# A change to a kernel

A Trainium2 kernel in raw Bass. Each change is traced through the code before it is run; then its result is given, and at the end why.

## The inputs

From the reference program:

~~~python
kernel_name = 'mk_seq_preln_d1_jaxref_r8_72a439'
_drawn_inputs = setup_inputs
def setup_inputs(seed: int=0):
    np.random.seed(seed)
    _w = jnp.asarray
    def _L0_attn_setup():
        import jax, jax.numpy as jnp
        import numpy as np
        B, N, D = (4, 512, 128)
        H, F = (16, 128)
        HD = D // H
        key = jax.random.key(seed)
        k1, k2, k3, k4, k5 = jax.random.split(key, 5)
        x = jax.random.normal(k1, (B, N, D), dtype=jnp.float32)
        W_qkv = jax.random.normal(k2, (3 * D, D), dtype=jnp.float32) * np.sqrt(2.0 / D)
        proj = jax.random.normal(k3, (H, HD, F), dtype=jnp.float32) / np.sqrt(HD)
        W_out = jax.random.normal(k4, (D, D), dtype=jnp.float32) * np.sqrt(2.0 / D)
        b_out = jnp.zeros((D,), dtype=jnp.float32)
        return {'x': x, 'W_qkv': W_qkv, 'proj': proj, 'W_out': W_out, 'b_out': b_out}
    _L0_attn_in = _L0_attn_setup()
    def _L0_ffn_setup():
        import jax, jax.numpy as jnp
        import numpy as np
        EMBED_DIM = 128
        HIDDEN_DIM = 512
        NUM_EXPERTS = 8
        TOP_K = 2
        key = jax.random.key(seed)
        ks = jax.random.split(key, 4)
        std1 = float(np.sqrt(2.0 / EMBED_DIM))
        std2 = float(np.sqrt(2.0 / HIDDEN_DIM))
        x = jax.random.normal(ks[0], (1, 256, EMBED_DIM), dtype=jnp.float32)
        w_router = jax.random.normal(ks[1], (EMBED_DIM, NUM_EXPERTS), dtype=jnp.float32) * 0.02
        w1 = jax.random.normal(ks[2], (NUM_EXPERTS, EMBED_DIM, HIDDEN_DIM), dtype=jnp.float32) * std1
        b1 = jnp.zeros((NUM_EXPERTS, HIDDEN_DIM), dtype=jnp.float32)
        w2 = jax.random.normal(ks[3], (NUM_EXPERTS, HIDDEN_DIM, EMBED_DIM), dtype=jnp.float32) * std2
        b2 = jnp.zeros((NUM_EXPERTS, EMBED_DIM), dtype=jnp.float32)
        return {'x': x, 'w_router': w_router, 'w1': w1, 'b1': b1, 'w2': w2, 'b2': b2}
    _L0_ffn_in = _L0_ffn_setup()
    _d = {'L0_attn_x': _L0_attn_in['x'], 'L0_attn_W_qkv': _L0_attn_in['W_qkv'], 'L0_attn_proj': _L0_attn_in['proj'], 'L0_attn_W_out': _L0_attn_in['W_out'], 'L0_attn_b_out': _L0_attn_in['b_out'], 'L0_ffn_w_router': _L0_ffn_in['w_router'], 'L0_ffn_w1': _L0_ffn_in['w1'], 'L0_ffn_b1': _L0_ffn_in['b1'], 'L0_ffn_w2': _L0_ffn_in['w2'], 'L0_ffn_b2': _L0_ffn_in['b2']}
    _x0 = _d['L0_attn_x']
    _d['L0_attn_x'] = jax.random.normal(jax.random.fold_in(jax.random.key(seed), 1), (8, 256, 128), dtype=_x0.dtype)
    del _x0
    return _d
def setup_inputs(seed=0):
    import zlib
    import numpy as np
    out = dict(_drawn_inputs(seed))
    spreads = {'L0_attn_b_out': (0.0, 0.1), 'L0_ffn_b1': (0.0, 0.377), 'L0_ffn_b2': (0.0, 0.378)}
    factors = {}
    for name, (base, spread) in spreads.items():
        noise = np.random.default_rng([zlib.crc32(name.encode()), seed]).standard_normal(out[name].shape)
        drawn = base * np.exp(spread * noise) if base else spread * noise
        out[name] = jnp.asarray(drawn.astype(out[name].dtype))
    for name, factor in factors.items():
        out[name] = (out[name] * factor).astype(out[name].dtype)
    return out
~~~

## The kernel

This version passes the check below. Parts that the changes do not touch are left out, as marked.

~~~python
import math
from contextlib import ExitStack
import concourse.bass as bass
from concourse import mybir
F32 = mybir.dt.float32
F32R = mybir.dt.float32r
U32 = mybir.dt.uint32
ALU = mybir.AluOpType
ACT = mybir.ActivationFunctionType
AX = mybir.AxisListType
P = 128
D = 128
B, N = 8, 256
T = B * N // P
TPB = N // P
H, HD, F = 16, 8, 128
G = 4
# ... lines 18 to 25 stand in the diff
E, HID = 8, 512
C = HID // P
GT = 512
TG = GT // P
NG = T * P // GT
EPS = 1e-5
# ... lines 32 to 34 left out
CONSTS = 6
def build(nc, x, wqkvT, proj3, woT, bout, wr, wcat, b1, b2, ident, expert_no, gates_dram, out):
    with ExitStack() as ctx:
        def sb(name, shape, dt=F32):
            return ctx.enter_context(nc.sbuf_tensor(name, shape, dt))
        def ps(name, shape):
            return ctx.enter_context(nc.psum_tensor(name, shape, F32))
        def sem(name):
            return ctx.enter_context(nc.semaphore(name))
        ident_s = sb("ident_s", [P, P])
# ... lines 45 to 49 left out
        w_raw = sb("w_raw", [P, 2, 2, HID])
        w_hi = sb("w_hi", [P, 2, E, HID], F32R)
        w_lo = sb("w_lo", [P, 2, E, HID], F32R)
        b1_s = sb("b1_s", [P, E, C])
        b2_s = sb("b2_s", [D, E])
        expert_no_s = sb("expert_no_s", [P, E])
        half_neg = sb("half_neg", [P, TC])
# ... lines 57 to 62 left out
        qk_hi = sb("qk_hi", [D, 2, T * P], F32R)
        qk_lo = sb("qk_lo", [D, 2, T * P], F32R)
        v_all = sb("v_all", [P, T, D])
        v_z = sb("v_z", [P, 2, TPB, H, 2 * SLOT])
        stack = sb("stack", [KS, 2, G, 2, N], F32R)
        exps = sb("exps", [P, RING, 512])
        feats = sb("feats", [P, FR, 512])
        xn = feats[:, 0:2, :].rearrange("p k (j d) -> p k j d", d=D)
        proj_raw = feats[0:KS - 1, 4:8, :].rearrange("p a n -> p (a n)")
        xnT = exps[:, 0:2, :]
        kvT = sb("kvT", [P, 2 * F])
        kv_z = sb("kv_z", [F, H, 2 * SLOT])
        atT = sb("atT", [P, 2 * N])
        rden = sb("rden", [P, TPB * H])
        attn = sb("attn", [P, TPB, D])
        attnT = sb("attnT", [D, N])
        stats2 = sb("stats2", [P, TPB, 6])
        mv2 = sb("mv2", [P, TPB, 2])
        rstd2 = sb("rstd2", [P, TPB])
        x1_cur = sb("x1_cur", [P, 2, TPB, D])
        xn2 = sb("xn2", [P, TPB, D])
        xn2T = v_all[:].rearrange("p t d -> p (t d)")
        lmax = sb("lmax", [P, T])
        lexp = sb("lexp", [P, T, E])
        lsum = sb("lsum", [P, T])
        probs = sb("probs", [P, T, E])
        top8 = sb("top8", [P, T, 8])
        topi = sb("topi", [P, T, 8], U32)
# ... lines 91 to 98 stand in the diff
        gate_w = exps[:, 0:2, :]
        gel_hi = qk_hi[:, 0, :].rearrange("p (a n) -> p a n", n=GT)
        gel_lo = qk_lo[:, 0, :].rearrange("p (a n) -> p a n", n=GT)
# ... lines 102 to 111 stand in the diff
        projw_in = sem("projw_in")
        gate_in = [sem("gate_in_even"), sem("gate_in_odd")]
        w_in = [sem("w_in_even"), sem("w_in_odd")]
        x_in = [sem("x_in_0"), sem("x_in_1"), sem("x_in_rest")]
        pool_set = sem("pool_set")
# ... lines 117 to 125 left out
        xnT_sb = sem("xnT_sb")
        qk_mm = sem("qk_mm")
        v_mm = sem("v_mm")
        hi_done = sem("hi_done")
        lo_done = sem("lo_done")
        v_done = sem("v_done")
        feat_mm = sem("feat_mm")
        exp_done = sem("exp_done")
        feat_done = sem("feat_done")
        feat_used = sem("feat_used")
        vz_done = sem("vz_done")
        kvT_sb = sem("kvT_sb")
        kvz_ps = sem("kvz_ps")
        kvz_sb = sem("kvz_sb")
        atT_sb = sem("atT_sb")
# ... lines 141 to 145 left out
        attnT_sb = sem("attnT_sb")
        y_mm = sem("y_mm")
        x1_done = sem("x1_done")
        x1_kept = sem("x1_kept")
        l2_stats = sem("l2_stats")
        l2_mv = sem("l2_mv")
        l2_veps = sem("l2_veps")
        l2_rstd = sem("l2_rstd")
        l2_xn = sem("l2_xn")
        xn2T_ps = sem("xn2T_ps")
        xn2T_sb = sem("xn2T_sb")
# ... lines 157 to 159 left out
        whi_done = sem("whi_done")
        wlo_done = sem("wlo_done")
# ... lines 162 to 164 left out
        shifted = sem("shifted")
# ... lines 166 to 173 left out
        down_mm = sem("down_mm")
        gated_done = sem("gated_done")
        acc_done = sem("acc_done")
# ... lines 177 to 201 stand in the diff
            with eng.Fori(2, NG) as g:
                body(g, True, True)
            body(NG, False, True)
        x1_v = x_all[:].rearrange("p (b j) d -> p b (j d)", j=TPB)
        xn2T_v = xn2T.rearrange("p (b n) -> p b n", n=N)
        block = ctx.enter_context(nc.Block())
        @block.sync
        def _(sp):
# ... lines 210 to 218 left out
            hi_v = qk_hi[:].bitcast(F32).rearrange("p s (b n) -> p s b n", n=N)
            lo_v = qk_lo[:].bitcast(F32).rearrange("p s (b n) -> p s b n", n=N)
            st = stack[:].bitcast(F32)
            def stack_batch(b, k, hi_rows, lo_rows):
                for g in range(G):
                    there = stack_first[g] if is_first(b) else stack_in[k]
                    rows = slice(32 * g, 32 * g + 32)
                    for at, src in ((0, hi_rows), (32, lo_rows), (64, hi_rows)):
                        sp.dma_start(st[at:at + 32, k, g, :, :], src[rows]).then_inc(there, 16)
            sp.dma_start(woT_s[:], woT).then_inc(consts_in, 16)
            sp.dma_start(bout_s[:], bout).then_inc(consts_in, 16)
            sp.dma_start(wr_s[:], wr).then_inc(consts_in, 16)
            sp.dma_start(expert_no_s[:], expert_no).then_inc(consts_in, 16)
            sp.dma_start(b1_s[:], b1).then_inc(consts_in, 16)
            sp.dma_start(b2_s[:], b2).then_inc(consts_in, 16)
            sp.wait_ge(hi_done, 1)
# ... lines 235 to 255 stand in the diff
                sp.wait_ge(gateT_sb, g + 1)
                if g:
                    sp.wait_ge(gate_out, 16 * g)
                sp.dma_start(gates_v[:, g, :], gate_T[:, g % 2, :]).then_inc(gate_out, 16)
            def body(g, units, tail):
                if is_first(g):
                    gates_out(0)
                if units:
                    sp.wait_ge(gate_out, g * 16 + 16)
                    sp.sem_inc(sp_met)
                for e in range(E if units else 4):
                    if units:
                        if not (isinstance(g, int) and g == 0 and e < 2):
                            sp.wait_ge(gated_done, g * E + (e - 1))
                            sp.sem_inc(sp_met)
                        sp.dma_start(gate_w[:, e % 2, :], gates_v[e:e + 1, g, :].to_broadcast((P, GT))
                                     ).then_inc(gate_in[e % 2], 16)
                    if is_first(g) and e >= 5:
                        gates_out(e - 4)
# ... lines 275 to 281 stand in the diff
        def _(pool):
            pool.memset(half_neg[:], -0.5).then_inc(pool_set, 1)
            pool.memset(euler[:], math.e).then_inc(pool_set, 1)
            pool.wait_ge(pool_set, 2)
# ... lines 286 to 289 left out
            for c in range(CH):
# ... lines 291 to 294 left out
                pool.wait_ge(pool_set, 1)
                pool.tensor_tensor(rstd[:, ts], rstd[:, ts], half_neg[:], ALU.pow).then_inc(ln_rstd, 1)
            pool.wait_ge(ln_rstd, CH)
            pool.memset(stack[96:97, 1].bitcast(F32).rearrange("p g s n -> p (g s n)"), 1.0).then_inc(ones_set, 1)
            pool.wait_ge(ones_set, 3)
            pool.memset(v_z[:], 0.0).then_inc(pool_set, 1)
            pool.memset(kv_z[:], 0.0).then_inc(pool_set, 1)
            pool.wait_ge(pool_set, 3)
            ones_at = v_z[:].rearrange("p k j (s l h) c -> p l (k j s) h c", s=2, l=2)
# ... lines 304 to 351 stand in the diff
                for e in range(1, n_experts):
                    n = 7 * g + (e - 1)
                    if is_first(g) and e == 3:
                        t0 = logits_at[1][0]
                        last = lexp[:, t0:T, :].rearrange("p t e -> p (t e)")
                        pool.wait_ge(shifted, 2)
                        pool.tensor_tensor(last, euler[:], last, ALU.pow).then_inc(lexp_done, 1)
                        x_lo_of(3)
                    pool.wait_ge(gated_done, g * E + (e + 1))
# ... lines 361 to 368 left out
        def _(dve):
# ... lines 370 to 375 left out
            def norm_of(c):
                dve.wait_ge(ln_rstd, c + 1)
                if c >= 2:
                    dve.wait_ge(xnT_ps, c - 1)
                for j in range(TC):
                    t = c * TC + j
                    dve.tensor_scalar(xn[:, c % 2, j, :], x_all[:, t, :], mv[:, t, 0:1], rstd[:, t:t + 1],
                                      ALU.subtract, ALU.mult).then_inc(ln_xn, 1)
# ... lines 384 to 403 left out
            dve.tensor_tensor(proj_st[64:96, :], proj_raw[64:96, :], proj_st[64:96, :].bitcast(F32),
                              ALU.subtract).then_inc(proj_split, 1)
            lo_of(2)
            lo_of(3)
# ... lines 408 to 419 stand in the diff
                dve.wait_ge(atok_ps, b + 1)
                dve.tensor_scalar(rden[:], by_head[:, :, HD], 1e-8, None, ALU.add).then_inc(den_done, 1)
            def rden_of(b):
                dve.wait_ge(den_done, b + 1)
                dve.reciprocal(rden[:], rden[:]).then_inc(rden_done, 1)
            def attn_of(b):
                dve.wait_ge(rden_done, b + 1)
                dve.tensor_tensor(attn[:].rearrange("p j (h d) -> p (j h) d", d=HD), by_head[:, :, 0:HD],
                                  rden[:].rearrange("p (t o) -> p t o", o=1).to_broadcast((P, TPB * H, HD)),
                                  ALU.mult).then_inc(attn_done, 1)
            def x1_of(b, k):
# ... lines 431 to 460 stand in the diff
                nonlocal step
                step += 1
                ins.then_inc(route, 1)
# ... lines 464 to 466 left out
            def shifted_of(r):
                t0, t1, bank = logits_at[r]
# ... lines 469 to 505 left out
            def body(g, units, tail):
                for u in range(UE):
# ... lines 508 to 526 left out
                    if units and c % 2 == 1:
# ... lines 528 to 535 left out
                        dve.tensor_tensor(gel_lo[:, c, :], gel[:, c, :], gel_hi[:, c, :].bitcast(F32),
                                          ALU.subtract).then_inc(glo_done, 1)
                    if u % C == 3 and (units or u == 3) and not (u == 3 and not tail):
                        q = (u - 7) // C
                        ee, n = q % E, g * E + q
                        dve.wait_ge(down_mm, g * UE + (C * q + C))
                        dve.wait_ge(gate_in[ee % 2], g * (16 * E // 2) + 16 * (q // 2 + 1))
                        if ee == 0:
                            if tail:
                                dve.wait_ge(back_ps, g)
# ... lines 546 to 552 stand in the diff
                        dve.wait_ge(back_ps, g)
                        if isinstance(g, int) and g == 1:
# ... lines 555 to 561 stand in the diff
        def _(act):
            def xnT_of(c):
# ... lines 564 to 570 stand in the diff
                         feat_ps[:, 2 * (c % 2):2 * (c % 2) + 2, :]).then_inc(hi_done, 1)
            def v_of(c):
                act.wait_ge(v_mm, c + 1)
                act.copy(v_all[:, c * TC:(c + 1) * TC, :],
                         mix_ps[:].rearrange("p (t d) -> p t d", d=D)).then_inc(v_done, 1)
            xnT_of(0)
            act.wait_ge(projw_in, 16)
            act.copy(proj_st[0:KS - 1, :], proj_raw).then_inc(proj_split, 1)
# ... lines 579 to 581 left out
            for c in range(1, CH):
                if c + 1 < CH:
                    xnT_of(c + 1)
                hi_of(c)
                if c + 1 < CH:
# ... lines 587 to 629 stand in the diff
            x_hi_of(0)
            t1 = logits_at[0][1]
            act.wait_ge(shifted, 1)
            act.activation(lexp[:, 0:t1, :], lexp[:, 0:t1, :], ACT.Exp).then_inc(lexp_done, 1)
            act.wait_ge(pool_set, 1)
            act.activation(warm[:], half_neg[:, 0:1], ACT.Gelu_apprx_tanh)
            atT_of(B - 1)
            def body(g, units, tail):
                for u in range(UE if units else 0):
                    e, c = u // C, u % C
# ... lines 640 to 653 stand in the diff
                        act.wait_ge(gelu_done, g * UE + u)
                        if not (isinstance(g, int) and g == 0 and u < 5):
                            act.wait_ge(down_mm, g * UE + (u - 4))
                        act.copy(gel_hi[:, c - 1, :], gel[:, c - 1, :]).then_inc(ghi_act, 1)
                    if is_first(g) and u - 1 in GATES_AT:
                        q = GATES_AT[u - 1]
                        act.wait_ge(gateT_ps, q + 1)
                        if q >= 2:
                            act.wait_ge(gate_out, 16 * (q - 1))
                        act.copy(gate_T[:, q % 2, :], gate_bank(q)[0:E, :]).then_inc(gateT_sb, 1)
            groups(act, body)
        @block.tensor
        def _(pe):
# ... lines 667 to 670 left out
            def xnT_of(c):
# ... lines 672 to 674 left out
                for j in range(TC):
                    mm = pe.transpose(xnT_bank(c)[:, j * P:(j + 1) * P], xn[:, c % 2, j, :], ident_s[:])
                mm.then_inc(xnT_ps, 1)
            def qk_of(c):
# ... lines 679 to 681 left out
                for s in range(2):
                    mm = pe.matmul(feat_ps[:, 2 * (c % 2) + s, :], wqkvT_s[:, s * D:(s + 1) * D], xnT[:, c % 2, :],
                                   start=True, stop=True)
                mm.then_inc(qk_mm, 1)
            def v_of(c):
                if c:
                    pe.wait_ge(v_done, c)
                for j in range(TC):
                    mm = pe.matmul(mix_ps[:, j * D:(j + 1) * D], xnT[:, c % 2, j * P:(j + 1) * P],
# ... lines 691 to 696 left out
            for c in range(1, CH):
# ... lines 698 to 700 left out
                if c + 1 < CH:
                    v_of(c)
# ... lines 703 to 710 stand in the diff
                                   proj_st[:, g * 512:(g + 1) * 512], start=True, stop=True)
                else:
                    for h in (2 * (u - 8), 2 * (u - 8) + 1):
                        mm = pe.matmul(feat_ps[:, bank, (h % 2) * N:(h % 2 + 1) * N],
# ... lines 715 to 744 stand in the diff
                for j in range(TPB):
# ... lines 746 to 799 stand in the diff
                for t in range(t0, t1):
# ... lines 801 to 816 stand in the diff
                n = g * UE + u
                if u % 2:
# ... lines 819 to 822 left out
                if c == 0 and not (isinstance(g, int) and g == 0 and e < 2):
                    pe.wait_ge(gated_done, g * E + u // C - 1)
                if isinstance(n, int) and n == C:
# ... lines 826 to 837 stand in the diff
                if units:
                    pe.wait_ge(xhi_done, g + 1)
                    pe.wait_ge(xlo_done, g + 1)
                for u in range(UE if units else 8):
# ... lines 842 to 849 left out
                    if (units and u >= LAG) or (tail and u < LAG):
                        down(g, u - LAG)
# ... lines 852 to 865 stand in the diff
                        q = GATES_AT[u]
                        pe.wait_ge(gates_done, (1, 2, 2, 3)[q])
                        if q == 1:
                            pe.wait_ge(shifted, 2)
                        if q >= 2:
                            pe.wait_ge(gateT_sb, q)
                        for t in range(TG):
                            mm = pe.transpose(gate_bank(q)[0:E, t * P:(t + 1) * P], gate[:, 4 * q + t, :], ident_s[:])
                        mm.then_inc(gateT_ps, 1)
                    if tail and u == 7:
                        if units:
                            if not (isinstance(g, int) and g == 1):
# ... lines 878 to 884 stand in the diff
                            pe.wait_ge(gated_done, g * E)
                            mm = back_of(gated[:, 1, :], False, True)
                        mm.then_inc(back_ps, 1)
            groups(pe, body)
# ... lines 889 to 921 left out
~~~

## The check

Each version is built for the chip and then run in the instruction-level simulator with its race detector on. The run must end, and the outputs must be finite and agree with the reference within bounds. A version can fail by a data race, a semaphore race, a deadlock, NaN or inf, wrong values, a read of memory that it has not written, or a refusal by the build. The simulator fills memory that was never written with NaN and refuses most reads of bytes that still belong to an earlier tile.

## Change 1, to the kernel above

~~~diff
--- before.py
+++ after.py
@@ -18,8 +18,8 @@
 HG = H // G
 KS = 97
 U = 16
-RING = 4
-FR = 8
+RING = 6
+FR = 12
 SLOT = 16
 CH = 4
 TC = T // CH
@@ -91,8 +91,8 @@
         topf = sb("topf", [P, T, 2])
         chosen = sb("chosen", [P, 2, T, E])
         gate = sb("gate", [P, T, E])
-        gate_T = sb("gate_T", [E, 2, GT])
-        res = sb("res", [P, TG, D])
+        gate_T = exps[0:E, 3:5, :]
+        res = exps[:, 2, :].rearrange("p (t d) -> p t d", d=D)
         gel = feats[:, 0:4, :]
         acc = feats[:, 4, :]
         gated = feats[:, 6:8, :]
@@ -102,10 +102,11 @@
         x_hi = qk_hi[:, 1, :].rearrange("p (g n) -> p g n", n=GT)
         x_lo = qk_lo[:, 1, :].rearrange("p (g n) -> p g n", n=GT)
         feat_ps = ps("feat_ps", [P, RING, 512])
-        kv_ps = ps("kv_ps", [P, 512])
-        at_ps = ps("at_ps", [P, 512])
+        sum_ps = ps("sum_ps", [P, 512])
         mix_ps = ps("mix_ps", [P, 512])
-        x_ps = ps("x_ps", [P, 512])
+        aux_ps = feat_ps[:, 2, :]
+        x_ps = feat_ps[:, 1, :]
+        hid_at = (3, 4, 5, 0)
         consts_in = sem("consts_in")
         first_in = sem("first_in")
         ones_set = sem("ones_set")
@@ -177,25 +178,20 @@
         back_ps = sem("back_ps")
         res_done = sem("res_done")
         stored = sem("stored")
-        dve_met = sem("dve_met")
-        pool_met = sem("pool_met")
         sp_met = sem("sp_met")
         stack_in = [sem("stack_in_even"), sem("stack_in_odd")]
         stack_first = [sem(f"stack_first_{g}") for g in range(G)]
-        logits_at = ((0, T - TG, kv_ps), (T - TG, T, at_ps))
+        logits_at = ((0, T - TG, aux_ps), (T - TG, T, aux_ps))
+        def used_by(n):
+            u = n % U
+            return n // U * U + (u + 1 if u < 8 else 8 + (u - 8) // 2 * 2 + 2)
         def is_first(b):
             return isinstance(b, int) and b == 0
-        def batches(eng, body):
-            body(0, 0, 0, True, False, False)
-            body(1, 1, 0, True, True, False)
-            with eng.Fori(0, B // 2 - 1) as i:
-                body(i * 2 + 2, 0, i + 1, True, True, True)
-                body(i * 2 + 3, 1, i + 1, True, True, True)
         GATES_AT = {2: 0, 18: 1, 22: 2, 28: 3}
         def xnT_bank(c):
-            return x_ps if c % 2 == 0 else kv_ps
+            return feat_ps[:, 4 + c % 2, :]
         def gate_bank(q):
-            return kv_ps if q == 0 else at_ps
+            return sum_ps if q == 0 else aux_ps
         def groups(eng, body):
             body(0, True, False)
             body(1, True, True)
@@ -235,21 +231,14 @@
             sp.wait_ge(lo_done, 1)
             for b in range(2):
                 stack_batch(b, b, hi_v[:, :, b, :], lo_v[:, :, b, :])
-            wcat_v = wcat.rearrange("(i k) p w n -> i k p w n", k=2)
-            hi_k = qk_hi[:].bitcast(F32).rearrange("p s (i k n) -> p s i k n", n=N, k=2)
-            lo_k = qk_lo[:].bitcast(F32).rearrange("p s (i k n) -> p s i k n", n=N, k=2)
-            with sp.Fori(1, B // 2) as i:
-                for k in range(2):
-                    sp.wait_ge(feat_mm, i * (2 * U) + (k - 1) * U)
-                    sp.sem_inc(sp_met)
-                    sp.wait_ge(hi_done, i + 1)
-                    sp.sem_inc(sp_met)
-                    sp.wait_ge(lo_done, i + 1)
-                    sp.sem_inc(sp_met)
-                    stack_batch(i, k, hi_k[:, :, i, k, :], lo_k[:, :, i, k, :])
-                    sp.wait_ge(wlo_done, i * 2 + (k - 1))
-                    sp.sem_inc(sp_met)
-                    sp.dma_start(w_raw[:, k, :, :], wcat_v[i, k]).then_inc(w_in[k], 16)
+            for b in range(2, B):
+                k = b % 2
+                sp.wait_ge(feat_mm, (b - 1) * U)
+                sp.wait_ge(hi_done, b // 2 + 1)
+                sp.wait_ge(lo_done, b // 2 + 1)
+                stack_batch(b, k, hi_v[:, :, b, :], lo_v[:, :, b, :])
+                sp.wait_ge(wlo_done, b - 1)
+                sp.dma_start(w_raw[:, k, :, :], wcat[b]).then_inc(w_in[k], 16)
             ot = out.rearrange("(g t p) d -> g p t d", p=P, t=TG)
             gates_v = gates_dram.rearrange("e (g n) -> e g n", n=GT)
             def gates_out(g):
@@ -275,7 +264,7 @@
                     if tail and e == 3:
                         sp.wait_ge(res_done, g)
                         sp.sem_inc(sp_met)
-                        sp.dma_start(ot[g - 1], res[:]).then_inc(stored, 16)
+                        sp.dma_start(ot[g - 1], res).then_inc(stored, 16)
             groups(sp, body)
             sp.wait_ge(stored, 16 * NG)
         @block.gpsimd
@@ -304,48 +293,51 @@
             for l in range(2):
                 pool.memset(ones_at[:, l, :, :, SLOT * l + HD], 1.0).then_inc(pool_set, 1)
             v_src = v_all[:].rearrange("p (b j) (s l h d) -> p b l (j s) h d", j=TPB, s=2, l=2, h=HG)
-            def body(b, k, r, units, tail, norm):
-                if units:
-                    pool.wait_ge(v_done, r + 1)
-                    pool.sem_inc(pool_met)
-                    if not (isinstance(b, int) and b < 2):
-                        pool.wait_ge(feat_used, b * U - (2 * U - 8))
-                        pool.sem_inc(pool_met)
-                    for l in range(2):
-                        dst = v_z[:, k, :, :, :].rearrange("p j (s l h) c -> p l (j s) h c", s=2, l=2)
-                        pool.tensor_copy(dst[:, l, :, :, SLOT * l:SLOT * l + HD], v_src[:, b, l]).then_inc(vz_done, 1)
-                if norm:
-                    pool.wait_ge(x1_done, b - 1)
-                    pool.sem_inc(pool_met)
-                    pool.wait_ge(l2_mv, b * 2 - 2)
-                    pool.sem_inc(pool_met)
-                    pool.tensor_scalar(rstd2[:], mv2[:, :, 1], EPS, None, ALU.add).then_inc(l2_veps, 1)
-                    pool.wait_ge(l2_veps, b - 1)
-                    pool.tensor_tensor(rstd2[:], rstd2[:], half_neg[:, 0:TPB], ALU.pow).then_inc(l2_rstd, 1)
-                    pool.wait_ge(l2_rstd, b - 1)
-                    pool.sem_inc(pool_met)
-                    for j in range(TPB):
-                        pool.tensor_scalar(xn2[:, j, :], x1_cur[:, k, j, :], mv2[:, j, 0:1], rstd2[:, j:j + 1],
-                                           ALU.subtract, ALU.mult).then_inc(l2_xn, 1)
-                    pool.tensor_copy(x1_v[:, b - 2, :], x1_cur[:, k].rearrange("p j d -> p (j d)")).then_inc(x1_kept, 1)
-                if is_first(b):
+            def vz_of(b):
+                k = b % 2
+                pool.wait_ge(v_done, b // 2 + 1)
+                if b >= 2:
+                    pool.wait_ge(feat_used, (b - 2) * U + 8)
+                for l in range(2):
+                    dst = v_z[:, k, :, :, :].rearrange("p j (s l h) c -> p l (j s) h c", s=2, l=2)
+                    pool.tensor_copy(dst[:, l, :, :, SLOT * l:SLOT * l + HD], v_src[:, b, l]).then_inc(vz_done, 1)
+            def norm_of(b):
+                k = b % 2
+                pool.wait_ge(x1_done, b + 1)
+                pool.wait_ge(l2_mv, b * 2 + 2)
+                pool.tensor_scalar(rstd2[:], mv2[:, :, 1], EPS, None, ALU.add).then_inc(l2_veps, 1)
+                pool.wait_ge(l2_veps, b + 1)
+                pool.tensor_tensor(rstd2[:], rstd2[:], half_neg[:, 0:TPB], ALU.pow).then_inc(l2_rstd, 1)
+                pool.wait_ge(l2_rstd, b + 1)
+                for j in range(TPB):
+                    pool.tensor_scalar(xn2[:, j, :], x1_cur[:, k, j, :], mv2[:, j, 0:1], rstd2[:, j:j + 1],
+                                       ALU.subtract, ALU.mult).then_inc(l2_xn, 1)
+                pool.tensor_copy(x1_v[:, b, :], x1_cur[:, k].rearrange("p j d -> p (j d)")).then_inc(x1_kept, 1)
+            def split_of(e):
+                k = e % 2
+                pool.wait_ge(w_in[k], e // 2 * 16 + 16)
+                pool.tensor_copy(w_hi[:, :, e, :], w_raw[:, k, :, :]).then_inc(whi_done, 1)
+                pool.wait_ge(whi_done, e + 1)
+                pool.tensor_tensor(w_lo[:, :, e, :], w_raw[:, k, :, :], w_hi[:, :, e, :].bitcast(F32),
+                                   ALU.subtract).then_inc(wlo_done, 1)
+            for b in range(B):
+                vz_of(b)
+                if b >= 2:
+                    norm_of(b - 2)
+                if b == 0:
                     pool.wait_ge(consts_in, 16 * CONSTS)
                     pool.wait_ge(ln_xn, T)
                     pool.tensor_tensor(x_all[:], x_all[:],
                                        bout_s[:].rearrange("p (o d) -> p o d", o=1).to_broadcast((P, T, D)),
                                        ALU.add).then_inc(xb_done, 1)
-                if units:
-                    pool.wait_ge(whi_done, b * 2 + 2)
-                    pool.tensor_tensor(w_lo[:, :, b, :], w_raw[:, k, :, :], w_hi[:, :, b, :].bitcast(F32),
-                                       ALU.subtract).then_inc(wlo_done, 1)
-            batches(pool, body)
+                split_of(b)
             def x_lo_of(g):
                 pool.wait_ge(xhi_done, g + 1)
                 pool.tensor_tensor(x_lo[:, g, :], xn2T[:, g * GT:(g + 1) * GT], x_hi[:, g, :].bitcast(F32),
                                    ALU.subtract).then_inc(xlo_done, 1)
             x_lo_of(0)
-            body(B, 0, B // 2, False, True, True)
-            body(B + 1, 1, B // 2, False, False, True)
+            norm_of(B - 2)
+            norm_of(B - 1)
             x_lo_of(1)
             x_lo_of(2)
             def sum_experts(g, n_experts):
@@ -408,12 +400,10 @@
             by_head = mix_ps[:].rearrange("p (t c) -> p t c", c=SLOT)
             def l2_stats_of(b, k):
                 dve.wait_ge(x1_done, b + 1)
-                dve.sem_inc(dve_met)
                 for j in range(TPB):
                     dve.bn_stats(stats2[:, j, :], x1_cur[:, k, j, :]).then_inc(l2_stats, 1)
             def l2_mv_of(b):
                 dve.wait_ge(l2_stats, b * 2 + 2)
-                dve.sem_inc(dve_met)
                 for j in range(TPB):
                     dve.bn_aggr(mv2[:, j, :], stats2[:, j, :]).then_inc(l2_mv, 1)
             def den_of(b):
@@ -431,30 +421,29 @@
                 dve.wait_ge(y_mm, b + 1)
                 dve.tensor_tensor(x1_cur[:, k].rearrange("p j d -> p (j d)"), mix_ps[:, 0:TPB * D], x1_v[:, b, :],
                                   ALU.add).then_inc(x1_done, 1)
-            def body(b, k, r, units, tail, norm):
+            for b in range(B):
                 for u in range(U):
-                    dve.wait_ge(exp_done, b * U + (u + 1))
-                    if not (isinstance(b, int) and b * U + u < FR):
-                        dve.wait_ge(feat_used, b * U + (u + 1 - FR))
-                    dve.scalar_tensor_tensor(out=feats[:, u % FR, :], in0=exps[:, u % RING, :], scalar=1.0,
-                                             in1=feat_ps[:, u % RING, :], op0=ALU.min, op1=ALU.max
+                    n = b * U + u
+                    dve.wait_ge(exp_done, n + 1)
+                    if n >= FR:
+                        dve.wait_ge(feat_used, used_by(n - FR))
+                    dve.scalar_tensor_tensor(out=feats[:, n % FR, :], in0=exps[:, n % RING, :], scalar=1.0,
+                                             in1=feat_ps[:, n % RING, :], op0=ALU.min, op1=ALU.max
                                              ).then_inc(feat_done, 1)
-                    if norm and u == 0:
-                        l2_stats_of(b - 2, k)
-                    if norm and u == 1:
+                    if b >= 2 and u == 0:
                         l2_mv_of(b - 2)
-                    if tail and u == 6:
+                    if b >= 1 and u == 4:
                         den_of(b - 1)
-                    if tail and u == 7:
+                    if b >= 1 and u == 5:
                         rden_of(b - 1)
-                    if tail and u == 8:
+                    if b >= 1 and u == 6:
                         attn_of(b - 1)
-                    if tail and u == 15:
-                        if isinstance(b, int):
+                    if b >= 1 and u == 14:
+                        if b == 1:
                             dve.wait_ge(xb_done, 1)
-                        x1_of(b - 1, 1 - k)
-            batches(dve, body)
-            l2_stats_of(B - 2, 0)
+                        x1_of(b - 1, 1 - b % 2)
+                    if b >= 1 and u == 15:
+                        l2_stats_of(b - 1, 1 - b % 2)
             l2_mv_of(B - 2)
             step = 0
             def link(ins):
@@ -546,7 +535,7 @@
                         elif not (isinstance(g, int) and g == 0 and ee < 3):
                             dve.wait_ge(acc_done, g * 7 + {1: 0, 2: -1, 7: -2}.get(ee, ee - 2))
                         dve.scalar_tensor_tensor(out=acc if ee == 0 else gated[:, ee % 2, :],
-                                                 in0=(x_ps, mix_ps)[ee % 2][:], scalar=b2_s[:, ee:ee + 1],
+                                                 in0=(x_ps, mix_ps[:])[ee % 2], scalar=b2_s[:, ee:ee + 1],
                                                  in1=gate_w[:, ee % 2, :], op0=ALU.add, op1=ALU.mult
                                                  ).then_inc(gated_done, 1)
                     if tail and u == 9:
@@ -555,7 +544,7 @@
                             dve.wait_ge(x1_kept, B)
                         else:
                             dve.wait_ge(stored, g * 16 - 16)
-                        dve.tensor_tensor(res[:].rearrange("p t d -> p (t d)"), kv_ps[:], x1_g[:, g - 1, :],
+                        dve.tensor_tensor(res.rearrange("p t d -> p (t d)"), sum_ps[:], x1_g[:, g - 1, :],
                                           ALU.add).then_inc(res_done, 1)
             groups(dve, body)
         @block.scalar
@@ -564,7 +553,7 @@
                 act.wait_ge(xnT_ps, c + 1)
                 if c >= 2:
                     act.wait_ge(v_mm, c - 1)
-                act.copy(xnT[:, c % 2, :], xnT_bank(c)[:]).then_inc(xnT_sb, 1)
+                act.copy(xnT[:, c % 2, :], xnT_bank(c)).then_inc(xnT_sb, 1)
             def hi_of(c):
                 act.wait_ge(qk_mm, c + 1)
                 act.copy(qk_hi[:, :, c * TC * P:(c + 1) * TC * P],
@@ -587,43 +576,42 @@
                     v_of(c)
             def atT_of(b):
                 act.wait_ge(feat_used, b * U + U)
-                act.copy(atT[:], at_ps[:]).then_inc(atT_sb, 1)
-            def attnT_of(b):
+                act.copy(atT[:], sum_ps[:]).then_inc(atT_sb, 1)
+            def attnT_of(b, bank):
                 act.wait_ge(attnT_ps, b + 1)
-                act.copy(attnT[:], at_ps[:, 0:N]).then_inc(attnT_sb, 1)
-            def xn2T_of(b):
+                act.copy(attnT[:], bank[:, 0:N]).then_inc(attnT_sb, 1)
+            def xn2T_of(b, bank):
                 act.wait_ge(xn2T_ps, b + 1)
-                act.copy(xn2T_v[:, b, :], at_ps[:, N:2 * N]).then_inc(xn2T_sb, 1)
-            def body(b, k, r, units, tail, norm):
+                act.copy(xn2T_v[:, b, :], bank[:, N:2 * N]).then_inc(xn2T_sb, 1)
+            def kvT_of(b):
+                act.wait_ge(feat_used, b * U + 8)
+                act.copy(kvT[:], sum_ps[:, 0:2 * F]).then_inc(kvT_sb, 1)
+            def kvz_of(b):
+                act.wait_ge(kvz_ps, b + 1)
+                src = sum_ps[:, 2 * F:4 * F].rearrange("p (s h l c) -> p l s h c", s=2, h=HG, l=2)
+                dst = kv_z[:].rearrange("p (s l h) c -> p l s h c", s=2, l=2)
+                for l in range(2):
+                    cp = act.copy(dst[:, l, :, :, SLOT * l:SLOT * l + SLOT], src[:, l])
+                cp.then_inc(kvz_sb, 1)
+            act.wait_ge(pool_set, 4)
+            for b in range(B):
                 for u in range(U):
-                    if units:
-                        act.wait_ge(feat_mm, b * U + (u + 1))
-                        act.activation(exps[:, u % RING, :], feat_ps[:, u % RING, :], ACT.Exp,
-                                       bias=-1.0).then_inc(exp_done, 1)
-                    if is_first(b) and u == 1:
+                    n = b * U + u
+                    act.wait_ge(feat_mm, n + 1)
+                    act.activation(exps[:, n % RING, :], feat_ps[:, n % RING, :], ACT.Exp,
+                                   bias=-1.0).then_inc(exp_done, 1)
+                    if b == 0 and u == 1:
                         v_of(CH - 1)
-                    if tail and u == 5:
+                    if b >= 1 and u == 5:
                         atT_of(b - 1)
-                    if norm and u == 10:
-                        xn2T_of(b - 2)
-                    if units and u in (2, 3):
-                        w = u - 2
-                        act.wait_ge(w_in[k], r * 16 + 16)
-                        act.copy(w_hi[:, w, b, :], w_raw[:, k, w, :]).then_inc(whi_done, 1)
-                    if units and u == 11:
-                        act.wait_ge(feat_used, b * U + 8)
-                        act.copy(kvT[:], kv_ps[:, 0:2 * F]).then_inc(kvT_sb, 1)
-                    if tail and u == 12:
-                        attnT_of(b - 1)
-                    if units and u == 13:
-                        act.wait_ge(kvz_ps, b + 1)
-                        src = kv_ps[:, 2 * F:4 * F].rearrange("p (s h l c) -> p l s h c", s=2, h=HG, l=2)
-                        dst = kv_z[:].rearrange("p (s l h) c -> p l s h c", s=2, l=2)
-                        for l in range(2):
-                            cp = act.copy(dst[:, l, :, :, SLOT * l:SLOT * l + SLOT], src[:, l])
-                        cp.then_inc(kvz_sb, 1)
-            act.wait_ge(pool_set, 4)
-            batches(act, body)
+                    if u == 13:
+                        if b >= 1:
+                            attnT_of(b - 1, mix_ps)
+                        kvT_of(b)
+                        if b >= 2:
+                            xn2T_of(b - 2, sum_ps)
+                    if u == 15:
+                        kvz_of(b)
             def x_hi_of(g):
                 act.wait_ge(xn2T_sb, 2 * g + 2)
                 act.copy(x_hi[:, g, :], xn2T[:, g * GT:(g + 1) * GT]).then_inc(xhi_done, 1)
@@ -640,14 +628,14 @@
                     act.wait_ge(hid_mm, g * UE + (u + 1))
                     if not (isinstance(g, int) and g == 0 and u < 4):
                         act.wait_ge(glo_done, g * UE + (u - 3))
-                    act.activation(gel[:, c, :], feat_ps[:, c, :], ACT.Gelu_apprx_tanh,
+                    act.activation(gel[:, c, :], feat_ps[:, hid_at[c], :], ACT.Gelu_apprx_tanh,
                                    bias=b1_s[:, e, c:c + 1]).then_inc(gelu_done, 1)
                     if is_first(g) and u == 2:
-                        xn2T_of(B - 2)
+                        xn2T_of(B - 2, aux_ps)
                     if is_first(g) and u == 4:
-                        attnT_of(B - 1)
+                        attnT_of(B - 1, aux_ps)
                     if is_first(g) and u == 11:
-                        xn2T_of(B - 1)
+                        xn2T_of(B - 1, aux_ps)
                     if is_first(g) and u in (6, 8, 14):
                         x_hi_of({6: 1, 8: 2, 14: 3}[u])
                     if c % 2 == 1:
@@ -703,8 +691,11 @@
             pe.wait_ge(proj_split, 2)
             pe.wait_ge(ones_set, 3)
             pe.wait_ge(lo_done, CH - 1)
-            def feature(k, u):
-                bank = u % RING
+            def feature(b, u):
+                n, k = b * U + u, b % 2
+                bank = n % RING
+                if n >= RING:
+                    pe.wait_ge(feat_done, n - RING + 1)
                 if u < 8:
                     g, j = u // 2, u % 2
                     mm = pe.matmul(feat_ps[:, bank, :], stack[:, k, g, 1, j * P:(j + 1) * P],
@@ -715,30 +706,43 @@
                                        proj_st[:, h * F:(h + 1) * F], stack[:, k, h // HG, 0, :],
                                        start=True, stop=True)
                 mm.then_inc(feat_mm, 1)
-            def kv_round(k, u):
-                g, j = u // 2, u % 2
-                for h in range(HG):
-                    mm = pe.matmul(kv_ps[32 * h:32 * h + 32, (g // 2) * F:(g // 2 + 1) * F],
-                                   v_z[:, k, j, HG * g + h, :], feats[:, u, h * F:(h + 1) * F],
-                                   start=(g % 2 == 0 and j == 0), stop=(g % 2 == 1 and j == 1))
-                mm.then_inc(feat_used, 1)
-            def attn_round(g):
-                for h in range(HG):
-                    mm = pe.matmul(at_ps[32 * h:32 * h + 32, (g // 2) * N:(g // 2 + 1) * N],
-                                   kv_z[:, HG * g + h, :], feats[:, 2 * g + h // 2, (h % 2) * N:(h % 2 + 1) * N],
-                                   start=(g % 2 == 0), stop=(g % 2 == 1))
-                mm.then_inc(feat_used, 2)
+            def kv_rounds(b, us):
+                pe.wait_ge(feat_done, b * U + us[-1] + 1)
+                for u in us:
+                    g, j = u // 2, u % 2
+                    at = (b * U + u) % FR
+                    for h in range(HG):
+                        mm = pe.matmul(sum_ps[32 * h:32 * h + 32, (g // 2) * F:(g // 2 + 1) * F],
+                                       v_z[:, b % 2, j, HG * g + h, :], feats[:, at, h * F:(h + 1) * F],
+                                       start=(g % 2 == 0 and j == 0), stop=(g % 2 == 1 and j == 1))
+                    mm.then_inc(feat_used, 1)
+            def attn_rounds(b, gs):
+                pe.wait_ge(feat_done, b * U + 8 + 2 * gs[-1] + 2)
+                for g in gs:
+                    at = [(b * U + 8 + 2 * g + i) % FR for i in range(2)]
+                    for h in range(HG):
+                        mm = pe.matmul(sum_ps[32 * h:32 * h + 32, (g // 2) * N:(g // 2 + 1) * N],
+                                       kv_z[:, HG * g + h, :], feats[:, at[h // 2], (h % 2) * N:(h % 2 + 1) * N],
+                                       start=(g % 2 == 0), stop=(g % 2 == 1))
+                    mm.then_inc(feat_used, 2)
+            def kvz_of(b):
+                pe.wait_ge(kvT_sb, b + 1)
+                for s in range(2):
+                    mm = pe.transpose(sum_ps[:, (2 + s) * F:(3 + s) * F], kvT[:, s * F:(s + 1) * F], ident_s[:])
+                mm.then_inc(kvz_ps, 1)
             def atok_of(b):
                 pe.wait_ge(atT_sb, b + 1)
+                if b:
+                    pe.wait_ge(x1_done, b)
                 for j in range(TPB):
                     for s in range(2):
                         mm = pe.transpose(mix_ps[:, (2 * j + s) * P:(2 * j + s + 1) * P],
                                           atT[:, s * N + j * P:s * N + (j + 1) * P], ident_s[:])
                 mm.then_inc(atok_ps, 1)
-            def attnT_of(b):
+            def attnT_of(b, bank):
                 pe.wait_ge(attn_done, b + 1)
                 for j in range(TPB):
-                    mm = pe.transpose(at_ps[:, j * P:(j + 1) * P], attn[:, j, :], ident_s[:])
+                    mm = pe.transpose(bank[:, j * P:(j + 1) * P], attn[:, j, :], ident_s[:])
                 mm.then_inc(attnT_ps, 1)
             def y_of(b):
                 pe.wait_ge(attnT_sb, b + 1)
@@ -746,54 +750,51 @@
                     mm = pe.matmul(mix_ps[:, j * D:(j + 1) * D], attnT[:, j * P:(j + 1) * P], woT_s[:],
                                    start=True, stop=True)
                 mm.then_inc(y_mm, 1)
-            def xn2T_of(b):
+            def xn2T_of(b, bank):
                 pe.wait_ge(l2_xn, b * 2 + 2)
                 for j in range(TPB):
-                    mm = pe.transpose(at_ps[:, N + j * P:N + (j + 1) * P], xn2[:, j, :], ident_s[:])
+                    mm = pe.transpose(bank[:, N + j * P:N + (j + 1) * P], xn2[:, j, :], ident_s[:])
                 mm.then_inc(xn2T_ps, 1)
-            def body(b, k, r, units, tail, norm):
-                if not is_first(b):
+            for b in range(B):
+                if b:
+                    k, r = b % 2, b // 2
                     pe.wait_ge(stack_in[k], r * (12 * 16) + 12 * 16 * k)
-                for u in range(U):
-                    if is_first(b) and u == 2:
-                        pe.wait_ge(lo_done, CH)
-                    if is_first(b) and u < 8 and u % 2 == 0:
-                        pe.wait_ge(stack_first[u // 2], 3 * 16)
-                    if units:
-                        if not (isinstance(b, int) and b * U + u < RING):
-                            pe.wait_ge(feat_done, b * U + (u + 1 - RING))
-                        feature(k, u)
-                    if is_first(b) and u == 0:
+                for q in range(U // 2):
+                    for u in (2 * q, 2 * q + 1):
+                        if b == 0 and u == 2:
+                            pe.wait_ge(lo_done, CH)
+                        if b == 0 and u < 8 and u % 2 == 0:
+                            pe.wait_ge(stack_first[u // 2], 3 * 16)
+                        feature(b, u)
+                    if b == 0 and q == 0:
                         v_of(CH - 1)
-                    if tail and u in (2, 3, 4):
-                        attn_round(u - 1)
-                    if units and u == 4:
+                    if b and q == 0:
+                        pe.wait_ge(kvz_sb, b)
+                        attn_rounds(b - 1, (0, 1))
+                    if b and q == 2:
+                        attn_rounds(b - 1, (2, 3))
+                    if b and q == 3:
+                        if b == 1:
+                            pe.wait_ge(consts_in, 16 * CONSTS)
+                            pe.wait_ge(v_done, CH)
+                        atok_of(b - 1)
+                    if q == 4:
                         pe.wait_ge(vz_done, b * 2 + 2)
-                    if units and 4 <= u < 12:
-                        kv_round(k, u - 4)
-                    if tail and u == 7:
-                        if norm:
-                            pe.wait_ge(x1_done, b - 1)
-                        atok_of(b - 1)
-                    if norm and u == 9:
-                        xn2T_of(b - 2)
-                    if tail and u == 11:
-                        if norm:
+                        if b:
+                            pe.wait_ge(atT_sb, b)
+                        kv_rounds(b, (0, 1, 2, 3))
+                    if q == 6:
+                        if b >= 1:
+                            attnT_of(b - 1, mix_ps)
+                        if b >= 2:
+                            xn2T_of(b - 2, sum_ps)
+                        kv_rounds(b, (4, 5, 6, 7))
+                    if q == 7:
+                        if b >= 2:
                             pe.wait_ge(xn2T_sb, b - 1)
-                        attnT_of(b - 1)
-                    if units and u == 13:
-                        pe.wait_ge(kvT_sb, b + 1)
-                        for s in range(2):
-                            mm = pe.transpose(kv_ps[:, (2 + s) * F:(3 + s) * F], kvT[:, s * F:(s + 1) * F], ident_s[:])
-                        mm.then_inc(kvz_ps, 1)
-                    if tail and u == 14:
-                        if isinstance(b, int):
-                            pe.wait_ge(consts_in, 16 * CONSTS)
-                        y_of(b - 1)
-                    if units and u == 15:
-                        pe.wait_ge(kvz_sb, b + 1)
-                        attn_round(0)
-            batches(pe, body)
+                        kvz_of(b)
+                        if b >= 1:
+                            y_of(b - 1)
             def logits_of(r):
                 t0, t1, bank = logits_at[r]
                 pe.wait_ge(xn2T_sb, t1 // TPB)
@@ -801,16 +802,16 @@
                     mm = pe.matmul(bank[:, (t - t0) * E:(t - t0 + 1) * E], xn2T[:, t * P:(t + 1) * P], wr_s[:],
                                    start=True, stop=True)
                     mm.then_inc(logit_mm, 1)
+            pe.wait_ge(kvz_sb, B)
+            attn_rounds(B - 1, (0, 1))
             logits_of(0)
-            pe.wait_ge(feat_done, B * U)
-            for g in (1, 2, 3):
-                attn_round(g)
+            attn_rounds(B - 1, (2, 3))
             pe.wait_ge(wlo_done, E)
             def up(g, u):
                 e, c = u // C, u % C
                 lhs = slice(c * P, (c + 1) * P)
                 for i, (w, xs) in enumerate(((w_hi, x_hi), (w_hi, x_lo), (w_lo, x_hi))):
-                    mm = pe.matmul(feat_ps[:, c, :], w[:, 0, e, lhs], xs[:, g, :], start=(i == 0), stop=(i == 2))
+                    mm = pe.matmul(feat_ps[:, hid_at[c], :], w[:, 0, e, lhs], xs[:, g, :], start=(i == 0), stop=(i == 2))
                 mm.then_inc(hid_mm, 1)
             def down(g, u):
                 e, c = (u // C) % E, u % C
@@ -826,12 +827,12 @@
                     pe.wait_ge(x1_done, B)
                 lhs = slice(c * P, (c + 1) * P)
                 for i, (w, xs) in enumerate(((w_hi, gel_hi), (w_hi, gel_lo), (w_lo, gel_hi))):
-                    mm = pe.matmul((x_ps, mix_ps)[e % 2][:], w[:, 1, e, lhs], xs[:, c, :],
+                    mm = pe.matmul((x_ps, mix_ps[:])[e % 2], w[:, 1, e, lhs], xs[:, c, :],
                                    start=(c == 0 and i == 0), stop=(c == C - 1 and i == 2))
                 mm.then_inc(down_mm, 1)
             def back_of(part, start, stop):
                 for t in range(TG):
-                    mm = pe.matmul(kv_ps[:, t * P:(t + 1) * P], part[:, t * P:(t + 1) * P], ident_s[:],
+                    mm = pe.matmul(sum_ps[:, t * P:(t + 1) * P], part[:, t * P:(t + 1) * P], ident_s[:],
                                    start=(start and t == 0), stop=(stop and t == TG - 1))
                 return mm
             def body(g, units, tail):
@@ -852,14 +853,15 @@
                     if is_first(g) and u == 1:
                         atok_of(B - 1)
                     if is_first(g) and u == 2:
-                        xn2T_of(B - 2)
+                        pe.wait_ge(shifted, 1)
+                        xn2T_of(B - 2, aux_ps)
                     if is_first(g) and u == 3:
                         pe.wait_ge(xn2T_sb, B - 1)
-                        attnT_of(B - 1)
+                        attnT_of(B - 1, aux_ps)
                     if is_first(g) and u == 4:
                         y_of(B - 1)
                     if is_first(g) and u == 11:
-                        xn2T_of(B - 1)
+                        xn2T_of(B - 1, aux_ps)
                     if is_first(g) and u == 15:
                         logits_of(1)
                     if is_first(g) and u in GATES_AT:
@@ -878,7 +880,7 @@
                                 pe.wait_ge(res_done, g - 1)
                             pe.wait_ge(acc_done, g * 7)
                             for t in range(TG):
-                                mm = pe.transpose(kv_ps[:, t * P:(t + 1) * P], acc[:, t * P:(t + 1) * P], ident_s[:])
+                                mm = pe.transpose(sum_ps[:, t * P:(t + 1) * P], acc[:, t * P:(t + 1) * P], ident_s[:])
                         else:
                             pe.wait_ge(gated_done, g * E - 1)
                             back_of(gated[:, 0, :], False, False)
~~~

### Trace

1. Inventory of the hunks, in order.
- `RING` 4→6, `FR` 8→12.
- `gate_T` becomes `exps[0:E, 3:5, :]`; `res` becomes `exps[:, 2, :]`.
- `kv_ps` and `at_ps` merge into `sum_ps`. `x_ps` is feat bank 1, `aux_ps` is feat bank 2, and `hid_at` is (3,4,5,0).
- `dve_met` and `pool_met` go, `used_by` arrives, and `xnT_bank` and `gate_bank` move.
- SP: the `Fori` is unrolled to `b` in 2..7.
- Pool: `vz_of`, `norm_of` and `split_of`; weight splitting moves here from ACT.
- DVE: ring index `n`, with the tail stages moved.
- ACT: one loop over `b`, with `kvT_of`, `kvz_of`, `attnT_of` and `xn2T_of` re-placed.
- PE: features go out in pairs `(2q, 2q+1)` with the other stages after each pair, and there is a new end of the attention phase.

2. PSUM space: `feat_ps` 6 banks + `sum_ps` 1 + `mix_ps` 1 = 8 banks of 2 KiB, exactly what a partition has.

3. SBUF space.
- Growth is 2×2048 + 4×2048 − 4096 − 2048 = 6144 bytes.
- Large tensors now, in bytes: `w_raw` 8192, `w_hi`/`w_lo` 65536, `qk_hi`/`qk_lo` 32768, `v_all` 8192, `v_z` 8192, `stack` 16384, `exps` 12288, `feats` 24576. Together 176128.
- `x_all` 8192, and `proj_st` 8192 by its use, give 192512.
- `kvT` 1024, `kv_z` 2048, `atT` 2048, `attn` 1024, `attnT` 1024, `x1_cur` 2048, `xn2` 1024 and `chosen` 1024 give 203776.
- `lexp`, `probs`, `top8`, `topi` and `gate` add 2560; `ident_s`, `wqkvT_s`, `woT_s` and `bout_s` about 3072. That makes 209408, plus roughly 1.5 KiB of small ones, so about 210900.
- The Trainium skill puts usable space near 208 KiB = 212992. It appears to fit, though some declarations are left out.

4. Does `used_by` match the increments? Kv rounds add 1 each and attention rounds add 2. For u=11 it gives 8+2+2 = 12, which is the count after attention round 1; for u=15 it gives 16. These match `mm.then_inc(feat_used, 1)` and `mm.then_inc(feat_used, 2)`.

5. Can the rings deadlock? Take batch b.
- Feature 16b+13 waits for `feat_done` 16b+8. DVE unit 16b+7 waits for `used_by(16b-5)` = 16b−4, met by `attn_rounds(b-1, (0, 1))` at q=0.
- Feature 16b+15 needs unit 16b+9, hence `feat_used` 16b−2, met at q=2.
- Feature 16b+17 needs unit 16b+11, hence `feat_used` 16b, also from q=2.
- `kv_rounds` at q=4 needs `feat_done` 16b+4 and at q=6 needs 16b+8. Neither needs a later PE instruction.

No cycle appears here.

6. Can the side chains deadlock?
- ACT `atT_of(b-1)` at u=5 needs only PE's q=2.
- DVE `den_of` at u=4 needs `atok_of`, at q=3. Features 6 and 7 before it need only `feat_done` 16b+2, already given.
- PE `y_of` at q=7 needs `attnT_sb`, from ACT u=13, whose `kvT_of` needs the q=6 rounds.
- DVE `x1_of` at u=14 follows.
- Pool's `norm_of(b-2)` needs `l2_mv` 2b−2, given at DVE u=0 of batch b.

The order advances.

7. First trip, b=0, q=0: what else occupies the ring buffers? `xnT = exps[:, 0:2, :]` shares bytes with exp slots 0 and 1. The PE's last V projection reads them: `v_of(c)` with c = CH−1 = 3 uses `xnT[:, c % 2, j * P:(j + 1) * P]`, hence `exps[:, 1, :]`.
- Old order on PE: `feature(k, 0)`, then `v_of(CH - 1)`, then `feature(k, 1)`. `feat_mm` therefore reached 2 only after the V matmuls.
- New order: `for u in (2 * q, 2 * q + 1)` issues `feature(0, 0)` and `feature(0, 1)`. Only then does `if b == 0 and q == 0: v_of(CH - 1)` run.

8. Who writes `exps[:, 1, :]`, and on what wait? ACT at n=1 runs `act.wait_ge(feat_mm, n + 1)`, that is `feat_mm >= 2`, then `act.activation(exps[:, n % RING, :], ...)` with 1 % 6 = 1. The second increment comes from `feature(0, 1)`, which precedes the four V matmuls on PE. The Trainium skill says matmuls start and complete in program order; that puts the increment before the V matmuls and gives nothing after them.

9. Is there another edge from `v_of(3)` to that write? ACT's own `v_of(CH - 1)` waits for `v_mm` 4, but runs under `if b == 0 and u == 1`, after the n=1 activation. Its earlier waits concern chunks 0 to 2. `act.wait_ge(pool_set, 4)` sits before the loop and depends on Pool memsets. `v_of` on PE waits for `v_done` 3, which orders an earlier ACT copy before it, not the exp after it. `feat_done` from DVE unit 0 does not gate ACT n=1 either. The read and the overwrite of `exps[:, 1, :]` are unordered. Slot 0 holds chunk 2, whose V matmuls precede feature 0, so only slot 1 is exposed.

10. Shared `sum_ps`: `kv_rounds(b, 0..3)` writes after `atT_sb` b, so ACT's read of the attention sums is over. `xn2T_of` writes columns 256:512. ACT reads them at u=13 only after `kvT_of` has waited for `feat_used` 16b+8. But at q=6 `kv_rounds` follows `xn2T_of`: (g//2)·F is at most 128, so they touch columns 0:256 only. `kvz_of` then waits for `xn2T_sb`. The columns stay intact.

11. `mix_ps`: `attnT_of` waits for `attn_done`, `y_of` for `attnT_sb`, and the next `atok_of` for `x1_done`. For b=1 `v_done` CH covers the V copy.

12. End of attention: units 122 to 127 sit in banks 2,3,4,5,0,1. `logits_of(0)` writes bank 2 after `feat_done` 124, which covers unit 122. `x_ps` (bank 1) and `hid_at` banks are written after `feat_done` 128. `gate_T` and `res` in exp slots 2 to 4 are touched later still. `xn2T_of(B - 2, aux_ps)` waits for `shifted` 1, after the logits are read.

13. Weight splits: Pool waits for `w_in` and then `whi_done` e+1 before the subtraction; the operands are SBUF, legal for Pool. SP refills `w_raw` after `wlo_done` b−1, so both reads of that half are over.

14. Weighing: space is tight but appears to fit, and no cycle was found. The unordered pair in steps 7 to 9 exists on every schedule, early in batch 0, and the race detector should report it before outputs are compared. Where ACT's write falls late, the values could even be right, but the ordering is absent. The forecast is a data race on `exps[:, 1, :]` between PE's `v_of(3)` and ACT's second exponential.

Verdict before the run: it fails with a data race (chance of passing: 6 in 100).

### Result

The version failed with a data race.

~~~text
RaceCondition: Single-core race (core 0)
WRITE(exps) without proper synchronization with prior op READ(exps) which is PE instruction #42, but this WRITE is only synchronized with PE instructions through #41.
Prior Instruction I-2790 :  PE Matmult wait:S[v_done]>=3 out=[dt.float32@mix_ps_set:[[512, 128], [1, 128]]] in=[dt.float32@wqkvT_s_set+256:[[384, 128], [1, 128]], dt.float32@exps_set+512:[[3072, 128], [1, 128]]] start_tensor_calc=True stop_tensor_calc=True tile_size=(128, 128) tile_position=(0, 0) 
Current Instruction I-1856 : ACT Activation wait:S[feat_mm]>=2 out=[dt.float32@exps_set+512:[[3072, 128], [1, 512]]] in=[dt.float32@feat_ps_set+512:[[3072, 128], [1, 512]], -1, 1, 0] func=ActivationFunctionType.Exp  update:S[exp_done]++1
~~~

## Trying a fix

Steps 7 to 9 found it: the message's PE instruction #42 is in `v_of(3)`, reading `exps` at offset 512, and ACT's Exp waits only for `feat_mm` 2. A repair must put those reads before the second `feat_mm` increment, as the earlier order did.

~~~diff
--- before.py
+++ after.py
@@ -767,6 +767,6 @@
                             pe.wait_ge(stack_first[u // 2], 3 * 16)
                         feature(b, u)
-                    if b == 0 and q == 0:
-                        v_of(CH - 1)
+                        if b == 0 and u == 0:
+                            v_of(CH - 1)
                     if b and q == 0:
                         pe.wait_ge(kvz_sb, b)
~~~

With `v_of(CH - 1)` between the first two features, `feat_mm` reaches 2 after the V matmuls, so ACT's wait covers their reads of `exps[:, 1, :]`. The V stage needs `v_done` 3, which ACT gives before its exponential loop, so no cycle is added. No count or buffer changes. The remaining risk is a later fault hidden by this early stop, in the shared `sum_ps` or feature banks; their printed waits appear sufficient. Chance of passing: 77 in 100.

The patched version passed the check.

The patch cures the fault, and the check bears out the cause; the patched version was not run on a chip. It gives up unbroken issue of the first feature pair, `feature(0, 0)` and `feature(0, 1)`; the other pairs keep it. Another place would be ACT: a wait for `v_mm` to reach `CH` before its second exponential. So the "must" above was too strict: the reads have to come before ACT's write, not before the second `feat_mm` increment. That the later banks are safe rests on this one pass and on lines partly left out.

## Why change 1 failed

The deciding rule, from the Trainium skill's TensorE page, is that matmuls complete in program order: an increment covers earlier matmuls, never later ones. The earlier kernel held the same alias safely, because `v_of(CH - 1)` stood between `feature(k, 0)` and `feature(k, 1)`. Engines run independently, so a chip could also feed exponentials into V for chunk 3; how often was not measured.

The trace in hindsight. The forecast was right, and steps 7 to 9 decided it. Recounted: the SBUF sum of 209408 before the small tensors, `used_by` 12 and 16, and banks 2,3,4,5,0,1 for units 122 to 127 all hold. Step 3 took the `x_all` and `proj_st` sizes without their declarations. Step 12 rested on left-out lines for where `shifted` is incremented. Step 1 overstated one move: only the copy into `w_hi` came from ACT, while the subtraction into `w_lo` was on Pool before. In step 9, "chunks 0 to 2" holds for ACT's earlier waits on `v_mm` only: `hi_of(3)` waits for `qk_mm` 4, but that count comes before the matmuls of `v_of(3)` and does not cover them. The patched version differs from the failing one only in where `v_of(CH - 1)` stands, so its pass settles the doubts on space, deadlock, `sum_ps`, `mix_ps` and the late reuse of banks and exp slots, as far as the check goes.

To carry over. When a loop is regrouped so that a producer's increment moves ahead of a side task, recheck every buffer that the side task reads or writes, under any of its names: the semaphore count that used to be posted after those accesses may now be posted before them, and whoever waits on it needs another order.
